# A change to a kernel

A Trainium2 kernel in raw Bass. Each change is traced through the code before it is run; then its result is given, and at the end why.

## The inputs

From the reference program:

~~~python
kernel_name = 'mk_flamingo_gated_d1_seqx_r8_348f5e'
~~~

The reference program's inputs, by name, type and shape:

~~~text
x: float32 [8, 128, 256]
ctx_2048: float32 [8, 128, 256]
g_xattn: float32 [1]
g_ffn: float32 [1]
L0_xattn_ssm_kernel: float32 [16, 256]
L0_xattn_D: float32 [16]
L0_ffn_router_w: float32 [256, 8]
L0_ffn_router_b: float32 [8]
L0_ffn_expert_w: float32 [8, 256, 256]
L0_ffn_expert_b: float32 [8, 256]
L0_ffn_out_w: float32 [256, 256]
L0_ffn_out_b: float32 [256]
~~~

## The kernel

This version passes the check below. Parts that the changes do not touch are left out, as marked.

~~~python
from contextlib import ExitStack
import concourse.bass as bass
from concourse import mybir
F32 = mybir.dt.float32
F32R = mybir.dt.float32r
U32 = mybir.dt.uint32
ALU = mybir.AluOpType
ACT = mybir.ActivationFunctionType
P = 128
HD = 8
HB = HD // 2
EPS = 1e-5
RING = 4
SLOTS = 6
RAW = 4
LOADS = 4
TOEP = ((0, 1), (1, 3), (4, 4), (8, 4), (12, 4))
BY_VECTOR = (0, 13, 18, 23, 28)
FOLDED = (2, 4)
WARM_UP = (12, 1, 6, 1, 5, 5)
SUMS = (16, 18, 19, 21)
ZTS = (27, 29, 30, 31)
ROUTER_SPLIT = 27
X_SCALES, X1_SCALES = 13, 27
ROUTER_REL = 15
WREL = (17, 21, 27)
RAW_SPLITS = (0, 1, 3, 5, 7)
LATE_SUMS = (1, 2, 3, 4)
LATE_ZTS = (10, 10, 12, 12)
LATE_ROUTE = 13
PROJECTION_SPLIT = 6
MIXED = (13, 15, 19, 21, 23, 25, 29)
PROJECTED = 5
def flamingo_kernel(nc, x, ctx_in, g_xattn, g_ffn, ssm_kernel, ssm_d, router_w, router_b, expert_w, expert_b,
                    out_w, out_b, out):
    B, S, L = x.shape
    H = ssm_kernel.shape[0]
    E = expert_w.shape[0]
    C = L // P
    G = 2
    BG = B // G
    CB = C * BG
    ND = HB * HD
    NP = ND + HB
    HX = HD + HB - 1
    BL = B // LOADS
    EP = E // 2
    assert S == P and H * HD == P and L == C * P and C == 2 and E * 4 * L * 4 <= 16 * 2048
    with ExitStack() as stack:
        def sb(name, shape, dt=F32):
            return stack.enter_context(nc.sbuf_tensor(name, shape, dt))
        def sem(name):
            return stack.enter_context(nc.semaphore(name))
        x_t = sb("x_t", [P, B * L])
        ctx_t = sb("ctx_t", [P, B * L])
        q_t = sb("q_t", [P, B * L])
        ctxT_t = sb("ctxT_t", [P, G * H * HX * CB])
        qT_t = sb("qT_t", [P, G * H * HX * CB])
        kv_t = sb("kv_t", [P, SLOTS * CB * NP])
        toep_t = sb("toep_t", [P, H * L])
        zq_t = sb("zq_t", [P, G * CB * HD * P])
        w_hi_t = sb("w_hi_t", [P, C * E * L], F32R)
# ... lines 63 to 72 left out
        obias = sb("obias", [P, L])
        rw_t = sb("rw_t", [P, C * E])
        rwlast = sb("rwlast", [P, E])
        rw_hi = sb("rw_hi", [P, C * E], F32R)
# ... lines 77 to 100 left out
        scratch = nc.dram_tensor("kpad_dram", [H, L + P], F32, kind="Internal").ap()
        xv = x_t[:, :].rearrange("p (b l) -> p b l", b=B)
        cv = ctx_t[:, :].rearrange("p (b l) -> p b l", b=B)
        qv = q_t[:, :].rearrange("p (b l) -> p b l", b=B)
# ... lines 105 to 113 left out
        zT_lo = zT_lo_t[:, :].rearrange("p (b c n) -> p b c n", b=B, c=C)
        raw = ctx_t[:, :].rearrange("p (r c n) -> p r c n", r=RAW, c=C)
        wlast = wlast_t[:, :].rearrange("p (e n) -> p e n", e=E)
        mix = mix_t[:, :].rearrange("p (s n) -> p s n", s=BG)
        taps, kpad = mix_t[0:H, 0:L], mix_t[0:H, L:2 * L + P]
# ... lines 119 to 124 left out
        lgT_sb = qT_t[0:E, 0:BG * P]
        rw = rw_t[:, :].rearrange("p (c n) -> p c n", c=C)
        topiv = topi[:, :].rearrange("p (b e) -> p b e", b=BG)
        tops = top[:, :].rearrange("p (b e) -> p b e", b=BG)
# ... lines 129 to 131 left out
        ring = [stack.enter_context(nc.psum_tensor(f"ring{i}", [P, 512], F32)) for i in range(RING)]
        red = [stack.enter_context(nc.psum_tensor(f"red{i}", [P, 512], F32)) for i in range(2)]
        zbank = stack.enter_context(nc.psum_tensor("zbank", [P, 512], F32))
        obank = stack.enter_context(nc.psum_tensor("obank", [P, 512], F32))
# ... lines 136 to 145 left out
        x_in = [sem(f"x_in{i}") for i in range(LOADS)]
        x_rows_in = [sem(f"x_rows_in{b}") for b in range(B)]
        toeplitz_in = [sem(f"toeplitz_in{i}") for i in range(len(TOEP))]
        router_in = sem("router_in")
        router_bias_in = sem("router_bias_in")
        last_rows_in = sem("last_rows_in")
        weights_in = [sem(f"weights_in{i}") for i in range(E)]
        bias_in = [sem(f"bias_in{i}") for i in range(E)]
# ... lines 154 to 169 left out
        bias_added = sem("bias_added")
        context_transposed = sem("context_transposed")
        queries_transposed = sem("queries_transposed")
        convolved = sem("convolved")
# ... lines 174 to 197 left out
        dve_products_ready = sem("dve_products_ready")
        dve_folded = sem("dve_folded")
        row_stats_ready = sem("row_stats_ready")
        moments_ready = sem("moments_ready")
# ... lines 202 to 210 left out
        tops_copied = sem("tops_copied")
        gap_ready = sem("gap_ready")
        indices_ready = sem("indices_ready")
        gate_pair_ready = sem("gate_pair_ready")
        hits_ready = sem("hits_ready")
        gates_ready = sem("gates_ready")
        mixed_in = sem("mixed_in")
        out_weights_low_ready = sem("out_weights_low_ready")
        mixture_low_ready = sem("mixture_low_ready")
        y_ready = sem("y_ready")
        block = stack.enter_context(nc.Block())
        BLOCKS = [(b, k) for k in range(EP) for b in range(BG)] + [(b, k) for b in range(BG, B) for k in range(EP)]
        def due(schedule, n):
            return [i for i, at in enumerate(schedule) if at == n]
        def added(b, k):
            return 2 * BLOCKS.index((b, k)) + 2
        def rows(src, b0, n):
            return src[b0:b0 + n].rearrange("b s l -> s b l")
        def load(eng, dst, src, done, i):
            eng.dma_start(dst[:, BL * i:BL * (i + 1), :], rows(src, BL * i, BL)).then_inc(done[i], 16)
        def by_channel(src, b):
            return bass.AP(src.tensor, b * S * L, [[L, HD], [HD * L, H], [1, L]])
        def everywhere(src, offset, n):
            return bass.AP(src.tensor, offset, [[0, P], [1, n]])
        def backwards(tensor, width, offset):
            return bass.AP(tensor, offset + P - 1, [[width, P], [P, C], [-1, P]])
        def windows(tensor, g, h):
            return bass.AP(tensor, (g * H + h) * HX * CB, [[G * H * HX * CB, P], [CB, HB], [1, HD * CB]])
        def raw_weights(sp, e):
            if e >= RAW:
                sp.wait_ge(weights_high_ready, e - RAW + 1)
                sp.wait_ge(weights_low_ready, e - RAW + 1)
            sp.dma_start(raw[:, e % RAW], expert_w[e].rearrange("(c p) n -> p c n", c=C)).then_inc(weights_in[e], 16)
        def raw_bias(sp, e):
            sp.wait_ge(weights_in[e], 16)
            sp.dma_start(raw[P - 1:P, e % RAW, 1, :], expert_b[e:e + 1, :]).then_inc(bias_in[e], 16)
        @block.sync
        def _(sp):
            sp.dma_start(taps[:, :], ssm_kernel).then_inc(taps_in, 16)
            sp.dma_start(dcol[:, :], ssm_d.rearrange("(h a) -> h a", a=1)).then_inc(taps_in, 16)
            sp.wait_ge(taps_reversed, 1)
            sp.wait_ge(constants_ready, 1)
            sp.dma_start(scratch, kpad[:, :]).then_inc(scratch_written, 16)
            for i in range(2, LOADS):
                load(sp, cv, ctx_in, context_in, i)
            sp.wait_ge(scratch_written, 16)
            for i, (h, n) in enumerate(TOEP):
                src = bass.AP(scratch.tensor, h * (P + L), [[1, P], [P + L, n], [1, L]])
                sp.dma_start(toep[:, h:h + n, :], src).then_inc(toeplitz_in[i], 16)
            for i in range(2, LOADS):
                load(sp, xn, x, x_in, i)
            for b in range(B):
                sp.dma_start(xv[:, b, :], by_channel(x, b)).then_inc(x_rows_in[b], 16)
            sp.dma_start(wlast, bass.AP(expert_w.tensor, (L - 1) * L,
                                        [[0, P], [L * L, E], [1, L]])).then_inc(last_rows_in, 16)
            sp.dma_start(rw, router_w.rearrange("(c p) n -> p c n", c=C)).then_inc(router_in, 16)
            sp.dma_start(rwlast[:, :], everywhere(router_w, (L - 1) * E, E)).then_inc(router_in, 16)
            sp.dma_start(obias[:, :], everywhere(out_b, 0, L)).then_inc(out_bias_in, 16)
            sp.dma_start(ow, out_w.rearrange("(c p) n -> p c n", c=C)).then_inc(out_weights_in, 16)
            sp.wait_ge(router_in, 32)
            sp.dma_start(rw_t[P - 1:P, E:2 * E], router_b.rearrange("(a n) -> a n", a=1)).then_inc(router_bias_in, 16)
            sp.wait_ge(context_transposed, B // BL)
            for e in range(RAW):
                raw_weights(sp, e)
            for e in range(RAW):
                raw_bias(sp, e)
            raw_weights(sp, RAW)
            for e in range(RAW + 1, E):
                raw_weights(sp, e)
                raw_bias(sp, e - 1)
            raw_bias(sp, E - 1)
            for b in range(B):
                sp.wait_ge(y_ready, b + 1)
                sp.dma_start(by_channel(out, b), xv[:, b, :]).then_inc(results_out, 16)
            sp.wait_ge(results_out, 16 * B)
        def by_vector(n):
            return n in BY_VECTOR
        def products(eng, n, done):
            g, h = divmod(n, H)
            if n % H < 2:
                eng.wait_ge(context_evacuated, 4 * (g + 1))
            if n >= SLOTS:
                eng.wait_ge(convolved, n - SLOTS + 1)
            head = ctxT[:, g, h].rearrange("p i a -> p (i a)")
            dst = kv[:, n % SLOTS].rearrange("p n a -> p (n a)")
            eng.tensor_tensor(dst[:, 0:ND * CB].rearrange("p (d i) -> p d i", d=HB),
                              head[:, 0:HD * CB].unsqueeze(1).to_broadcast([P, HB, HD * CB]), windows(ctxT_t, g, h),
                              ALU.mult)
            eng.tensor_tensor(dst[:, ND * CB:NP * CB], head[:, 0:HB * CB], head[:, HB * CB:HD * CB],
                              ALU.mult).then_inc(done, 1)
        def fold(eng, g, i, done):
            eng.wait_ge(read_out, (g + 1) * H)
            terms = zq[:, g].rearrange("p i n a -> p i (n a)")
            eng.tensor_tensor(terms[:, i], terms[:, i], terms[:, HB + i], ALU.add).then_inc(done, 1)
        @block.gpsimd
        def _(pool):
            def inverse_std(n):
                pool.tensor_tensor(rstd[:, BG * n:BG * (n + 1)], vareps[:, BG * n:BG * (n + 1)], neghalf[:, :],
                                   ALU.pow).then_inc(inverse_std_ready, 1)
            def scales(n):
                own = slice(BG * n, BG * (n + 1))
                pool.wait_ge(squares_ready, BG * n)
                pool.tensor_scalar(vareps[:, own], sumsq[:, own], 1.0 / L, EPS, ALU.mult,
                                   ALU.add).then_inc(variances_ready, 1)
                pool.wait_ge(variances_ready, n)
                inverse_std(n)
                pool.wait_ge(inverse_std_ready, n + 1)
                scale = rstd[:, own]
                if n == 1:
                    pool.wait_ge(tanh_ready, 1)
                    scale = qscale[:, own]
                    pool.tensor_scalar(scale, rstd[:, own], tgains[:, 0:1], None,
                                       ALU.mult).then_inc(late_query_scales_ready, 1)
                    pool.wait_ge(late_query_scales_ready, 1)
                pool.tensor_tensor(shift[:, own], negmean[:, own], scale, ALU.mult).then_inc(shifts_ready, 1)
            def relative(e):
                if e == 0:
                    pool.wait_ge(last_rows_in, 16)
                pool.wait_ge(bias_in[e], 16)
                r = e % RAW
                pool.tensor_tensor(raw[:, r, 0, :], raw[:, r, 0, :], wlast[:, e, :], ALU.subtract)
                pool.tensor_tensor(raw[0:P - 1, r, 1, :], raw[0:P - 1, r, 1, :], wlast[0:P - 1, e, :],
                                   ALU.subtract).then_inc(weights_relative, 1)
            def weights_low(e):
                pool.wait_ge(weights_high_ready, e + 1)
                pool.tensor_tensor(w_lo[:, :, e, :], raw[:, e % RAW], w_hi[:, :, e, :].bitcast(F32),
                                   ALU.subtract).then_inc(weights_low_ready, 1)
            pool.memset(kpad[:, L:L + P], 0.0).then_inc(constants_ready, 1)
            pool.memset(ident[:, :], 0.0).then_inc(zeroed, 1)
            pool.wait_ge(zeroed, 1)
            pool.affine_select(out=ident[:, :], in_=ident[:, :], compare_op=ALU.not_equal, fill=1.0, base=0,
                               pattern=[[-1, P]], channel_multiplier=1).then_inc(identity_ready, 1)
            pool.memset(neghalf[:, :], -0.5).then_inc(zeroed, 1)
            pool.iota(eids[:, :], pattern=[[1, E]], base=0, channel_multiplier=0,
                      allow_small_or_imprecise_dtypes=True).then_inc(constants_ready, 1)
            pool.wait_ge(zeroed, 2)
            for n in range(2 * H):
                if not by_vector(n):
                    products(pool, n, pool_products_ready)
                if n == 1:
                    pool.wait_ge(first_variances_ready, 1)
                    inverse_std(0)
                if n == X_SCALES:
                    scales(1)
                if n == ROUTER_REL:
                    pool.wait_ge(router_bias_in, 16)
                    pool.tensor_tensor(rw[:, 0], rw[:, 0], rwlast[:, :], ALU.subtract)
                    pool.tensor_tensor(rw[0:P - 1, 1], rw[0:P - 1, 1], rwlast[0:P - 1, :],
                                       ALU.subtract).then_inc(router_relative, 1)
                for i in due(WREL, n):
                    relative(i)
                for i in due(WREL, n - 2):
                    weights_low(i)
                if n == ZTS[0] - 1:
                    pool.wait_ge(queries_transposed, LOADS)
                    pool.memset(qv[:, :, L - 1:L], 1.0).then_inc(ones_ready, 1)
                if n == X1_SCALES:
                    scales(2)
            first = len(WREL)
            relative(first)
            relative(first + 1)
            fold(pool, 1, 2, pool_folded)
            weights_low(first)
            fold(pool, 1, 3, pool_folded)
            weights_low(first + 1)
            relative(first + 2)
            weights_low(first + 2)
            scales(3)
            for e in range(first + 3, E):
                relative(e)
                weights_low(e)
            for b in range(B):
                if b == 0:
                    pool.wait_ge(bias_scaled, 1)
                pool.wait_ge(z_ready, b + 1)
                pool.tensor_tensor(xv[:, b, :], xv[:, b, :], obias[:, :], ALU.add).then_inc(bias_added, 1)
        @block.scalar
        def _(act):
            act.preload_act_table(ACT.Gelu_apprx_tanh)
            for i in range(2):
                load(act, cv, ctx_in, context_in, i)
            for i in range(2):
                load(act, xn, x, x_in, i)
            act.dma_start(gains[:, 0:1], everywhere(g_xattn, 0, 1)).then_inc(gains_in, 16)
            act.dma_start(gains[:, 1:2], everywhere(g_ffn, 0, 1)).then_inc(gains_in, 16)
            def evacuate(dst, banks, ready, g, c, done):
                act.wait_ge(ready, (g + 1) * BG // BL)
                src = banks[c][:, :].rearrange("p (h i b) -> p h i b", h=H, i=HD)
                own = dst[:, g, :, :, BG * c:BG * (c + 1)]
                act.activation(own[:, :, 0:HD], src, ACT.Copy).then_inc(done, 1)
                act.activation(own[:, :, HD:HX], src[:, :, 0:HX - HD], ACT.Copy).then_inc(done, 1)
            def statistics(n):
                b, calls = n % B, n - BG
                if n >= B:
                    act.wait_ge(x1_ready, b + 1)
                elif b % BL == 0:
                    act.wait_ge(x_in[b // BL], 16)
                rows = xv if n >= B else xn
                act.activation(junk[:, 0:L], rows[:, b, :], ACT.Identity, scale=-1.0 / L,
                               accum_out=negmean[:, n:n + 1]).then_inc(means_ready, 1)
                act.wait_ge(means_ready, calls + 1)
                if calls:
                    act.wait_ge(squares_ready, calls)
                act.activation(junk[:, L:2 * L], rows[:, b, :], ACT.Square, bias=negmean[:, n:n + 1],
                               accum_out=sumsq[:, n:n + 1]).then_inc(squares_ready, 1)
            def queries(i):
                act.wait_ge(shifts_ready, 1)
                for b in range(BL * i, BL * (i + 1)):
                    act.activation(backwards(q_t, B * L, b * L), xn[:, b, :].rearrange("p (c n) -> p c n", c=C),
                                   ACT.Identity, scale=qscale[:, b:b + 1],
                                   bias=shift[:, b:b + 1]).then_inc(late_queries_ready, 1)
            def split_weights(e):
                act.wait_ge(weights_relative, e + 1)
                act.activation(w_hi[:, :, e, :], raw[:, e % RAW], ACT.Copy).then_inc(weights_high_ready, 1)
            def projection_high():
                act.wait_ge(out_weights_in, 16)
                act.activation(ow_hi_t[:, :], ow_t[:, :], ACT.Copy).then_inc(out_weights_high_ready, 1)
            def normalise(b):
                if b % BG == 0:
                    act.wait_ge(shifts_ready, 2 + b // BG)
                    act.wait_ge(ones_ready, 1)
                act.activation(qv[:, b, 0:L - 1], xv[:, b, 0:L - 1], ACT.Identity, scale=rstd[:, B + b:B + b + 1],
                               bias=shift[:, B + b:B + b + 1]).then_inc(z_ready, 1)
            def z_high(b):
                act.wait_ge(zT_ready, b + 1)
                act.activation(zT_hi[:, b].rearrange("p c n -> p (c n)"), zbanks[b % 2][:, 0:L],
                               ACT.Copy).then_inc(z_high_ready, 1)
            def route(g):
                act.wait_ge(logits_ready, g + 1)
                act.activation(lgT_sb[:, :], red[0][0:E, :], ACT.Copy).then_inc(logits_evacuated, 1)
            def half_gains():
                act.wait_ge(tanh_ready, 1)
                act.activation(halfg[:, 0:1], tgains[:, 1:2], ACT.Copy, scale=0.5).then_inc(half_gains_ready, 1)
                act.activation(halfg[:, 1:2], tgains[:, 1:2], ACT.Copy, scale=-0.5).then_inc(half_gains_ready, 1)
            def scale_bias():
                act.wait_ge(out_bias_in, 16)
                act.activation(obias[:, :], obias[:, :], ACT.Identity, scale=tgains[:, 1:2]).then_inc(bias_scaled, 1)
            def route_gates(g):
                act.wait_ge(gap_ready, g + 1)
                act.activation(tgap[:, :], gap[:, :], ACT.Tanh, scale=0.5).then_inc(gap_tanh_ready, 1)
                act.wait_ge(gap_tanh_ready, g + 1)
                act.wait_ge(half_gains_ready, 2)
                if g:
                    act.wait_ge(gates_ready, g)
                for k in range(2):
                    act.activation(gate2[:, BG * k:BG * (k + 1)], tgap[:, :], ACT.Identity, scale=halfg[:, k:k + 1],
                                   bias=halfg[:, 0:1]).then_inc(gate_pair_ready, 1)
            def activate(n):
                for e, m in ((0, 1), (1, 1)) if n == len(BLOCKS) - 1 else ((0, 2),):
                    act.wait_ge(experts_ready, n + e + 1)
                    y = ring[(n + e) % RING][:, 0:L * m]
                    act.activation(y, y, ACT.Gelu_apprx_tanh).then_inc(gelu_ready, 1)
            def mixed(b):
                act.wait_ge(mixture_transposed, b + 1)
                if b >= 2:
                    act.wait_ge(projected, b - 1)
                act.activation(mixT_hi[:, b % 2], obank[:, 0:C * P], ACT.Copy).then_inc(mixture_high_ready, 1)
            for c in range(C):
                evacuate(ctxT, red, context_transposed, 0, c, context_evacuated)
            act.wait_ge(gains_in, 32)
            act.activation(tgains[:, :], gains[:, :], ACT.Tanh).then_inc(tanh_ready, 1)
            half_gains()
            for c in range(C):
                evacuate(ctxT, red, context_transposed, 1, c, context_evacuated)
            evacuate(qT, (zbank, obank), queries_transposed, 0, 0, act_queries_evacuated)
            for b in range(BG, B):
                statistics(b)
            for i in range(2, LOADS):
                queries(i)
            for c in range(C):
                evacuate(qT, (zbank, obank), queries_transposed, 1, c, act_queries_evacuated)
            split_weights(0)
            split_weights(1)
            statistics(B)
            statistics(B + 1)
            split_weights(2)
            statistics(B + 2)
            statistics(B + 3)
            normalise(0)
            normalise(1)
            for b in range(BG):
                z_high(b)
                if b + 2 < BG:
                    normalise(b + 2)
            route(0)
            scale_bias()
            projection_high()
            for j, (b, k) in enumerate(BLOCKS):
                activate(j)
                for i in due(LATE_SUMS[1:], j):
                    statistics(B + BG + i + 1)
                for i in due(RAW_SPLITS, j):
                    split_weights(len(WREL) + i)
                if j == 1:
                    route_gates(0)
                    statistics(B + BG)
                if j == LATE_ZTS[0] - 2:
                    normalise(BG)
                    normalise(BG + 1)
                if j == LATE_ZTS[0] - 1:
                    normalise(BG + 2)
                    normalise(BG + 3)
                for i in due(LATE_ZTS, j):
                    z_high(BG + i)
                if j == LATE_ROUTE:
                    route(1)
                if j == LATE_ROUTE + 2:
                    route_gates(1)
                for i in due(MIXED, j):
                    mixed(i)
            act.wait_ge(mixture_transposed, B)
            act.activation(last_mixT[:, 0:P], obank[:, 0:P], ACT.Copy).then_inc(mixture_high_ready, 1)
        @block.tensor
        def _(pe):
            pe.wait_ge(identity_ready, 1)
            def warm_up(n, bank):
                for _ in range(n):
                    pe.transpose(bank[:, 0:P], ident[:, :], ident[:, :])
            def transposed(src, banks, produced, i):
                for c in range(C):
                    for b in range(BL * i, BL * (i + 1)):
                        last = pe.transpose(banks[c][:, :].rearrange("p (n b) -> p n b", b=BG)[:, :, b % BG],
                                            src[:, b, P * c:P * (c + 1)], ident[:, :])
                last.then_inc(produced, 1)
            def context(i):
                pe.wait_ge(context_in[i], 16)
                if i >= 2:
                    pe.wait_ge(context_evacuated, 4)
                transposed(cv, red, context_transposed, i)
            def queries(i):
                if i < 2:
                    pe.wait_ge(first_queries_ready, BL * (i + 1))
                else:
                    pe.wait_ge(late_queries_ready, BL * (i - 1))
                if i >= 2:
                    pe.wait_ge(act_queries_evacuated, 2)
                    pe.wait_ge(dve_queries_evacuated, 2)
                transposed(qv, (zbank, obank), queries_transposed, i)
            def ring_free(n):
                last = n - RING
                if last >= 2 * H:
                    pe.wait_ge(mixed_in, 2 * (last - 2 * H + 1))
                elif last >= 0:
                    pe.wait_ge(read_out, last + 1)
            def convolve(n):
                g, h = divmod(n, H)
                for i, (first, _) in enumerate(TOEP):
                    if n == first:
                        pe.wait_ge(toeplitz_in[i], 16)
                if by_vector(n):
                    pe.wait_ge(dve_products_ready, BY_VECTOR.index(n) + 1)
                else:
                    pe.wait_ge(pool_products_ready, n + 1 - sum(by_vector(m) for m in range(n)))
                ring_free(n)
                y = ring[n % RING][:, 0:NP * CB].rearrange("p (n a) -> p n a", a=CB)
                src = kv[:, n % SLOTS]
                first, second = slice(0, BG), slice(BG, CB)
                within, past = toep[:, h, P:2 * P], toep[:, h, 0:P]
                pe.matmul(y[:, :, first], within, src[:, :, first], start=True, stop=True)
                pe.matmul(y[:, :, second], past, src[:, :, first], start=True, stop=False)
                pe.matmul(y[:, :, second], within, src[:, :, second], start=False, stop=True).then_inc(convolved, 1)
            def sum_channels(b):
                g = b // BG
                if b % BG == 0:
                    pe.wait_ge(read_out, (g + 1) * H)
                if b >= 2:
                    pe.wait_ge(x1_ready, b - 1)
                if b == BG:
                    pe.wait_ge(logits_evacuated, 1)
                if b == BG + 1:
                    pe.wait_ge(indices_ready, 1)
                pe.wait_ge(dve_folded, (2, 4)[g])
                if g:
                    pe.wait_ge(pool_folded, 2)
                slots = [i for i in range(HD) if not HB <= i < HB + FOLDED[g]]
                for c in range(C):
                    for i in slots:
                        last = pe.matmul(red[b % 2][:, P * c:P * (c + 1)], zq[:, g, i, :, BG * c + b % BG], ident[:, :],
                                         is_transpose=True, start=(i == 0), stop=(i == slots[-1]))
                last.then_inc(summed, 1)
            def z_transposed(b):
                pe.wait_ge(z_ready, b + 1)
                if b >= 2:
                    pe.wait_ge(z_low_ready, b - 1)
                if b == BG:
                    pe.wait_ge(gates_ready, 1)
                for c in range(C):
                    last = pe.transpose(zbanks[b % 2][:, P * c:P * (c + 1)], qv[:, b, P * c:P * (c + 1)], ident[:, :])
                last.then_inc(zT_ready, 1)
            def route_logits(g):
                pe.wait_ge(router_split_ready, 2)
                pe.wait_ge(z_low_ready, BG * (g + 1))
                pe.wait_ge(x1_ready, BG * (g + 1))
                own = slice(BG * g, BG * (g + 1))
                for c in range(C):
                    for n, (w, z) in enumerate(((rw_hi, zT_hi), (rw_hi, zT_lo), (rw_lo, zT_hi))):
                        last = pe.matmul(red[0][0:E, :], w[:, E * c:E * (c + 1)], z[:, own, c, :],
                                         start=(c == 0 and n == 0), stop=(c == C - 1 and n == 2))
                last.then_inc(logits_ready, 1)
            def route_rows(g):
                pe.wait_ge(logits_evacuated, g + 1)
                for b in range(BG):
                    last = pe.transpose(red[1][:, E * b:E * (b + 1)], lgT_sb[:, P * b:P * (b + 1)], ident[0:E, 0:E])
                last.then_inc(logit_rows_ready, 1)
            def experts(n, b, k):
                ring_free(2 * H + n)
                h = ring[n % RING]
                if b == 0:
                    pe.wait_ge(weights_low_ready, 2 * k + 2)
                for e, m in ((0, 1), (1, 1)) if n == len(BLOCKS) - 1 else ((0, 2),):
                    if e:
                        h = ring[(n + 1) % RING]
# ... lines 623 to 632 left out
            def mix_transposed(b):
                pe.wait_ge(mixed_in, added(b, EP - 1))
                if b:
                    pe.wait_ge(mixture_low_ready, b)
                else:
                    pe.wait_ge(act_queries_evacuated, LOADS - 1)
                for c in range(C):
                    last = pe.transpose(obank[:, P * c:P * (c + 1)], mix[:, b % BG, P * c:P * (c + 1)], ident[:, :])
                last.then_inc(mixture_transposed, 1)
            def last_mixture():
                pe.wait_ge(mixture_low_ready, B - 1)
                for c in range(C):
                    pe.wait_ge(mixed_in, 2 * len(BLOCKS) + c)
                    pe.transpose((obank, red[1])[c][:, 0:P], mix[:, (B - 1) % BG, P * c:P * (c + 1)],
                                 ident[:, :]).then_inc(mixture_transposed, 1)
                pe.wait_ge(y_ready, B - 1)
                pe.wait_ge(mixture_high_ready, B)
                pe.matmul(zbank[:, 0:L], last_mixT[:, 0:P], ow[:, 0, :], start=True, stop=False)
                pe.wait_ge(mixture_low_ready, B)
                pe.matmul(zbank[:, 0:L], last_mixT[:, P:2 * P], ow[:, 1, :], start=False,
                          stop=True).then_inc(projected, 1)
# ... lines 654 to 670 left out
            for n in range(2 * H):
# ... lines 672 to 677 left out
                if n == 15:
                    queries(3)
                for i in due(SUMS, n):
                    sum_channels(i)
                for i in due(ZTS, n):
                    z_transposed(i)
            route_logits(0)
            for j, (b, k) in enumerate(BLOCKS):
                experts(j, b, k)
                for i in due(LATE_SUMS, j):
                    sum_channels(BG + i)
                for i in due(LATE_ZTS, j):
                    z_transposed(BG + i)
                if j == 0:
# ... lines 692 to 694 left out
                if j == LATE_ROUTE + 1:
                    route_rows(1)
                for i in due(MIXED, j - PROJECTED):
                    project(i)
                for i in due(MIXED, j):
                    mix_transposed(i)
            project(B - 2)
# ... lines 702 to 704 left out
        def _(dve):
            def statistics(b):
                dve.bn_stats(stats[:, 6 * b:6 * (b + 1)], xn[:, b, :]).then_inc(row_stats_ready, 1)
                dve.wait_ge(row_stats_ready, b + 1)
                dve.bn_aggr(mvv[:, b, :], stats[:, 6 * b:6 * (b + 1)]).then_inc(moments_ready, 1)
            def query_scales():
                dve.wait_ge(inverse_std_ready, 1)
                dve.wait_ge(tanh_ready, 1)
                dve.tensor_scalar(qscale[:, 0:BG], rstd[:, 0:BG], tgains[:, 0:1], None,
                                  ALU.mult).then_inc(first_query_scales_ready, 1)
            def evacuate_queries():
                dve.wait_ge(queries_transposed, 2)
                src = obank[:, :].rearrange("p (h i b) -> p h i b", h=H, i=HD)
                own = qT[:, 0, :, :, BG:CB]
                dve.tensor_copy(own[:, :, 0:HD], src).then_inc(dve_queries_evacuated, 1)
                dve.tensor_copy(own[:, :, HD:HX], src[:, :, 0:HX - HD]).then_inc(dve_queries_evacuated, 1)
            def queries(i):
                dve.wait_ge(first_query_scales_ready, 1)
                for b in range(BL * i, BL * (i + 1)):
                    dve.tensor_scalar(backwards(q_t, B * L, b * L), xn[:, b, :].rearrange("p (c n) -> p c n", c=C),
                                      mvv[:, b, 0:1], qscale[:, b:b + 1], ALU.subtract,
                                      ALU.mult).then_inc(first_queries_ready, 1)
            def query_products(n):
                g, h = divmod(n, H)
                if h == 0:
                    dve.wait_ge(act_queries_evacuated, 4 * g + 2)
                    dve.wait_ge(dve_queries_evacuated, 2)
                dve.wait_ge(convolved, n + 1)
                y = ring[n % RING][:, 0:NP * CB]
                pairs = y[:, 0:ND * CB].rearrange("p (d i a) -> p d i a", d=HB, i=HD)
                far = y[:, ND * CB:NP * CB].rearrange("p (i a) -> p i a", i=HB)
                q = qT[:, g, h]
                def terms(first, outer, inner, count):
                    at = (g * HD * P + h + first) * CB
                    return bass.AP(zq_t, at, [[G * CB * HD * P, P], *outer, [inner * CB, count], [1, CB]])
                dve.tensor_tensor(terms(HB * P, [[P * CB, HB]], H, HD), pairs,
                                  windows(qT_t, g, h).rearrange("p d (i a) -> p d i a", i=HD), ALU.mult)
                dve.tensor_tensor(terms(H, [[(P + H) * CB, HB - 1]], H, HD), pairs[:, 1:HB],
                                  q[:, 0:HD].unsqueeze(1).to_broadcast([P, HB - 1, HD, CB]), ALU.mult)
                dve.tensor_tensor(terms(0, [], P + H, HB), far, q[:, HB:HD], ALU.mult)
                dve.tensor_tensor(terms((HB - 1) * P + HB * H, [], H, HB), far, q[:, 0:HB],
                                  ALU.mult).then_inc(read_out, 1)
            def residual(b):
                dve.wait_ge(summed, b + 1)
                dve.wait_ge(x_rows_in[b], 16)
                row = xv[:, b, :].rearrange("p (c n) -> p c n", c=C)
                dve.tensor_tensor(row, backwards(red[b % 2], 512, 0), row, ALU.add).then_inc(x1_ready, 1)
            def z_low(b):
                dve.wait_ge(z_high_ready, b + 1)
                dve.tensor_tensor(zT_lo[:, b].rearrange("p c n -> p (c n)"), zbanks[b % 2][:, 0:L],
                                  zT_hi[:, b].rearrange("p c n -> p (c n)").bitcast(F32),
                                  ALU.subtract).then_inc(z_low_ready, 1)
            def projection_low():
                dve.wait_ge(out_weights_high_ready, 1)
                dve.tensor_tensor(ow_lo_t[:, :], ow_t[:, :], ow_hi_t[:, :].bitcast(F32),
                                  ALU.subtract).then_inc(out_weights_low_ready, 1)
            def mix_low(b):
                dve.wait_ge(mixture_high_ready, b + 1)
                dve.tensor_tensor(mixT_lo[:, b % 2], obank[:, 0:C * P], mixT_hi[:, b % 2].bitcast(F32),
                                  ALU.subtract).then_inc(mixture_low_ready, 1)
            def router_split():
                dve.wait_ge(router_relative, 1)
                dve.tensor_copy(rw_hi[:, :], rw_t[:, :]).then_inc(router_split_ready, 1)
                dve.wait_ge(router_split_ready, 1)
                dve.tensor_tensor(rw_lo[:, :], rw_t[:, :], rw_hi[:, :].bitcast(F32),
                                  ALU.subtract).then_inc(router_split_ready, 1)
            def choose(g):
                dve.wait_ge(logit_rows_ready, g + 1)
                for b in range(BG):
                    dve.max(topv[:, b, :], lgv[:, b, :]).then_inc(tops_ready, 1)
                dve.wait_ge(tops_ready, BG * (g + 1))
                dve.tensor_copy(tops, topv).then_inc(tops_copied, 1)
                dve.wait_ge(tops_copied, g + 1)
                if g:
                    dve.wait_ge(gap_tanh_ready, g)
                dve.tensor_tensor(gap[:, :], topv[:, :, 0], tops[:, :, 1], ALU.subtract).then_inc(gap_ready, 1)
                for b in range(BG):
                    last = dve.max_index(topiv[:, b, :], tops[:, b, :], lgv[:, b, :])
                last.then_inc(indices_ready, 1)
                dve.wait_ge(indices_ready, 3 * g + 1)
                dve.tensor_copy(topfv.rearrange("p k b -> p b k"), topiv[:, :, 0:2]).then_inc(indices_ready, 1)
                dve.wait_ge(indices_ready, 3 * g + 2)
                dve.tensor_tensor(hitv, eids[:, :].unsqueeze(1).unsqueeze(1).to_broadcast([P, 2, BG, E]),
                                  topfv.unsqueeze(3).to_broadcast([P, 2, BG, E]),
                                  ALU.is_equal).then_inc(indices_ready, 1)
            def weigh(g):
                dve.wait_ge(gate_pair_ready, 2 * g + 2)
                dve.wait_ge(indices_ready, 3 * g + 3)
                for k, weighed in enumerate((hitv[:, 0], lesser)):
                    dve.tensor_tensor(weighed, hitv[:, k],
                                      gate2[:, BG * k:BG * (k + 1)].unsqueeze(2).to_broadcast([P, BG, E]),
                                      ALU.mult).then_inc(hits_ready, 1)
                dve.wait_ge(hits_ready, 2 * g + 2)
                dve.tensor_tensor(gates[:, BG * g:BG * (g + 1), :], hitv[:, 0], lesser,
                                  ALU.add).then_inc(gates_ready, 1)
            def accumulate(n, b, k):
                dve.wait_ge(gelu_ready, n + 1)
                if k == 0 and b % BG == 0:
                    dve.wait_ge(gates_ready, b // BG + 1)
                if k == 0 and b >= BG:
                    dve.wait_ge(mixture_transposed, b - BG + 1)
                acc = mix[:, b % BG, :]
                for e in range(2):
                    gate = gates[:, b, 2 * k + e:2 * k + e + 1]
                    if n == len(BLOCKS) - 1 and e == 1:
                        dve.wait_ge(gelu_ready, n + 2)
                        dve.wait_ge(mixed_in, 2 * n + 1)
                        for c in range(C):
                            half = acc[:, P * c:P * (c + 1)]
                            dve.scalar_tensor_tensor(out=half, in0=ring[(n + 1) % RING][:, P * c:P * (c + 1)],
                                                     scalar=gate, in1=half, op0=ALU.mult, op1=ALU.add).then_inc(mixed_in, 1)
                    elif k == 0 and e == 0:
                        dve.tensor_scalar(acc, ring[n % RING][:, 0:L], gate, None, ALU.mult).then_inc(mixed_in, 1)
                    else:
                        dve.wait_ge(mixed_in, 2 * n + 1 if e else added(b, k - 1))
                        dve.scalar_tensor_tensor(out=acc, in0=ring[n % RING][:, L * e:L * (e + 1)], scalar=gate,
                                                 in1=acc, op0=ALU.mult, op1=ALU.add).then_inc(mixed_in, 1)
            def finish(b):
                dve.wait_ge(projected, b + 1)
                dve.wait_ge(bias_added, b + 1)
                dve.tensor_tensor(xv[:, b, :], zbank[:, 0:L], xv[:, b, :], ALU.add).then_inc(y_ready, 1)
            dve.wait_ge(taps_in, 32)
            dve.tensor_copy(kpad[:, 0:L - 1], bass.AP(mix_t, L - 1, [[BG * L, H], [-1, L - 1]]))
            dve.tensor_tensor(kpad[:, L - 1:L], taps[:, 0:1], dcol[:, :], ALU.add).then_inc(taps_reversed, 1)
            for b in range(BG):
                if b % BL == 0:
                    dve.wait_ge(x_in[b // BL], 16)
                statistics(b)
            dve.wait_ge(moments_ready, BG)
            dve.tensor_scalar(vareps[:, 0:BG], mvv[:, :, 1], EPS, None, ALU.add).then_inc(first_variances_ready, 1)
            products(dve, 0, dve_products_ready)
            query_scales()
            queries(0)
            queries(1)
            evacuate_queries()
            for n in range(2 * H):
                if by_vector(n + 3):
                    products(dve, n + 3, dve_products_ready)
                query_products(n)
                if n == H - 1:
                    for i in range(FOLDED[0]):
                        fold(dve, 0, i, dve_folded)
                if n == ROUTER_SPLIT:
                    router_split()
                for i in due(SUMS, n - 1):
                    residual(i)
                for i in due(ZTS, n):
                    z_low(i)
            for i in range(2):
                fold(dve, 1, i, dve_folded)
            choose(0)
            weigh(0)
            for j, (b, k) in enumerate(BLOCKS):
                if j == LATE_SUMS[0]:
                    residual(BG)
                if j == PROJECTION_SPLIT:
                    projection_low()
                for i in due(LATE_SUMS[1:], j):
                    residual(BG + i + 1)
                for i in due(LATE_ZTS, j):
                    z_low(BG + i)
                accumulate(j, b, k)
                if j == LATE_ROUTE + 1:
                    choose(1)
                if j == LATE_ROUTE + 2:
                    weigh(1)
                for i in due(MIXED, j - PROJECTED):
                    finish(i)
                for i in due(MIXED, j):
                    mix_low(i)
            finish(B - 2)
            dve.wait_ge(mixture_transposed, B + 1)
            dve.tensor_copy(last_mixT[:, P:2 * P], red[1][:, 0:P]).then_inc(mixture_low_ready, 1)
            finish(B - 1)
_INS = ["x", "ctx_2048", "g_xattn", "g_ffn", "L0_xattn_ssm_kernel", "L0_xattn_D", "L0_ffn_router_w", "L0_ffn_router_b",
        "L0_ffn_expert_w", "L0_ffn_expert_b", "L0_ffn_out_w", "L0_ffn_out_b"]
def kernel(**inputs):
    import numpy as _np
    import concourse.bacc as _bacc
    from concourse import mybir as _mybir
    from concourse.bass_utils import run_bass_kernel_spmd as _run
    nc = _bacc.Bacc("TRN2", target_bir_lowering=False, num_devices=1)
    arrays, args = {}, []
    for name in _INS:
        a = _np.ascontiguousarray(inputs[name])
        arrays[f"in_{name}"] = a
        args.append(nc.dram_tensor(f"in_{name}", a.shape, _mybir.dt.from_np(a.dtype), kind="ExternalInput").ap())
    shape = inputs["x"].shape
    args.append(nc.dram_tensor("out_0", shape, _mybir.dt.float32, kind="ExternalOutput").ap())
    flamingo_kernel(nc, *args)
    r = _run(nc, [arrays], core_ids=[0])
    return r.results[0]["out_0"]
~~~

## The check

Each version is built for the chip and then run in the instruction-level simulator with its race detector on. The run must end, and the outputs must be finite and agree with the reference within bounds. A version can fail by a data race, a semaphore race, a deadlock, NaN or inf, wrong values, a read of memory that it has not written, or a refusal by the build. The simulator fills memory that was never written with NaN and refuses most reads of bytes that still belong to an earlier tile. The race detector takes semaphore waits and drains, with what follows from them, as order. Queue order serves between TensorE's matmuls and transposes, except in the row-tile case below; on another engine it does not order a compute instruction's write after an earlier compute instruction's read, whatever the distance. It also counts as data races, when nothing orders them, two engines on one PSUM bank and 32-partition quadrant, reads included; two matmuls from different row tiles of one tiling mode into one bank and quadrant; and two Pool instructions in which different Q7 cores both read or both write the same 16 partitions, the cores being counted from each operand's start partition. A wait on an engine's compute instruction covers its earlier compute instructions. Most reads of SBUF or PSUM bytes last written under another tensor's name are refused, padding included.

## Change 1, to the kernel above

~~~diff
--- before.py
+++ after.py
@@ -15,18 +15,19 @@
 RAW = 4
 LOADS = 4
 TOEP = ((0, 1), (1, 3), (4, 4), (8, 4), (12, 4))
-BY_VECTOR = (0, 13, 18, 23, 28)
-FOLDED = (2, 4)
+BY_VECTOR = (0, 9, 14, 19, 24)
+FOLDED = (0, 4)
 WARM_UP = (12, 1, 6, 1, 5, 5)
-SUMS = (16, 18, 19, 21)
-ZTS = (27, 29, 30, 31)
-ROUTER_SPLIT = 27
-X_SCALES, X1_SCALES = 13, 27
+SUMS = (18, 20, 22, 24)
+ZTS = (31, 31, 31, 31)
+ROUTER_SPLIT = 21
+X_SCALES, X1_SCALES = 12, 31
 ROUTER_REL = 15
-WREL = (17, 21, 27)
+WREL = (13, 17, 21)
+EARLY = 3
 RAW_SPLITS = (0, 1, 3, 5, 7)
-LATE_SUMS = (1, 2, 3, 4)
-LATE_ZTS = (10, 10, 12, 12)
+LATE_SUMS = (3, 4, 5, 6)
+LATE_ZTS = (11, 11, 12, 12)
 LATE_ROUTE = 13
 PROJECTION_SPLIT = 6
 MIXED = (13, 15, 19, 21, 23, 25, 29)
@@ -241,6 +242,9 @@
                 sp.wait_ge(weights_high_ready, e - RAW + 1)
                 sp.wait_ge(weights_low_ready, e - RAW + 1)
             sp.dma_start(raw[:, e % RAW], expert_w[e].rearrange("(c p) n -> p c n", c=C)).then_inc(weights_in[e], 16)
+        def last_rows(sp, e, n):
+            src = bass.AP(expert_w.tensor, e * L * L + (L - 1) * L, [[0, P], [L * L, n], [1, L]])
+            sp.dma_start(wlast[:, e:e + n, :], src).then_inc(last_rows_in, 16)
         def raw_bias(sp, e):
             sp.wait_ge(weights_in[e], 16)
             sp.dma_start(raw[P - 1:P, e % RAW, 1, :], expert_b[e:e + 1, :]).then_inc(bias_in[e], 16)
@@ -259,23 +263,25 @@
                 sp.dma_start(toep[:, h:h + n, :], src).then_inc(toeplitz_in[i], 16)
             for i in range(2, LOADS):
                 load(sp, xn, x, x_in, i)
-            for b in range(B):
-                sp.dma_start(xv[:, b, :], by_channel(x, b)).then_inc(x_rows_in[b], 16)
-            sp.dma_start(wlast, bass.AP(expert_w.tensor, (L - 1) * L,
-                                        [[0, P], [L * L, E], [1, L]])).then_inc(last_rows_in, 16)
+            last_rows(sp, 0, EARLY)
             sp.dma_start(rw, router_w.rearrange("(c p) n -> p c n", c=C)).then_inc(router_in, 16)
             sp.dma_start(rwlast[:, :], everywhere(router_w, (L - 1) * E, E)).then_inc(router_in, 16)
+            sp.wait_ge(context_transposed, B // BL)
+            for e in range(EARLY):
+                raw_weights(sp, e)
+            sp.wait_ge(router_in, 32)
+            sp.dma_start(rw_t[P - 1:P, E:2 * E], router_b.rearrange("(a n) -> a n", a=1)).then_inc(router_bias_in, 16)
+            for e in range(EARLY):
+                raw_bias(sp, e)
+            for b in range(BG):
+                sp.dma_start(xv[:, b, :], by_channel(x, b)).then_inc(x_rows_in[b], 16)
+            last_rows(sp, EARLY, E - EARLY)
             sp.dma_start(obias[:, :], everywhere(out_b, 0, L)).then_inc(out_bias_in, 16)
             sp.dma_start(ow, out_w.rearrange("(c p) n -> p c n", c=C)).then_inc(out_weights_in, 16)
-            sp.wait_ge(router_in, 32)
-            sp.dma_start(rw_t[P - 1:P, E:2 * E], router_b.rearrange("(a n) -> a n", a=1)).then_inc(router_bias_in, 16)
-            sp.wait_ge(context_transposed, B // BL)
-            for e in range(RAW):
-                raw_weights(sp, e)
-            for e in range(RAW):
-                raw_bias(sp, e)
-            raw_weights(sp, RAW)
-            for e in range(RAW + 1, E):
+            raw_weights(sp, EARLY)
+            for b in range(BG, B):
+                sp.dma_start(xv[:, b, :], by_channel(x, b)).then_inc(x_rows_in[b], 16)
+            for e in range(EARLY + 1, E):
                 raw_weights(sp, e)
                 raw_bias(sp, e - 1)
             raw_bias(sp, E - 1)
@@ -324,8 +330,7 @@
                     pool.wait_ge(late_query_scales_ready, 1)
                 pool.tensor_tensor(shift[:, own], negmean[:, own], scale, ALU.mult).then_inc(shifts_ready, 1)
             def relative(e):
-                if e == 0:
-                    pool.wait_ge(last_rows_in, 16)
+                pool.wait_ge(last_rows_in, 16 if e < EARLY else 32)
                 pool.wait_ge(bias_in[e], 16)
                 r = e % RAW
                 pool.tensor_tensor(raw[:, r, 0, :], raw[:, r, 0, :], wlast[:, e, :], ALU.subtract)
@@ -359,7 +364,7 @@
                                        ALU.subtract).then_inc(router_relative, 1)
                 for i in due(WREL, n):
                     relative(i)
-                for i in due(WREL, n - 2):
+                for i in due(WREL, n - 4):
                     weights_low(i)
                 if n == ZTS[0] - 1:
                     pool.wait_ge(queries_transposed, LOADS)
@@ -477,13 +482,13 @@
                 statistics(b)
             for i in range(2, LOADS):
                 queries(i)
+            split_weights(0)
             for c in range(C):
                 evacuate(qT, (zbank, obank), queries_transposed, 1, c, act_queries_evacuated)
-            split_weights(0)
             split_weights(1)
+            split_weights(2)
             statistics(B)
             statistics(B + 1)
-            split_weights(2)
             statistics(B + 2)
             statistics(B + 3)
             normalise(0)
@@ -497,13 +502,12 @@
             projection_high()
             for j, (b, k) in enumerate(BLOCKS):
                 activate(j)
-                for i in due(LATE_SUMS[1:], j):
-                    statistics(B + BG + i + 1)
+                for i in due(LATE_SUMS, j - 1):
+                    statistics(B + BG + i)
                 for i in due(RAW_SPLITS, j):
                     split_weights(len(WREL) + i)
                 if j == 1:
                     route_gates(0)
-                    statistics(B + BG)
                 if j == LATE_ZTS[0] - 2:
                     normalise(BG)
                     normalise(BG + 1)
@@ -579,8 +583,8 @@
                     pe.wait_ge(logits_evacuated, 1)
                 if b == BG + 1:
                     pe.wait_ge(indices_ready, 1)
-                pe.wait_ge(dve_folded, (2, 4)[g])
                 if g:
+                    pe.wait_ge(dve_folded, 2)
                     pe.wait_ge(pool_folded, 2)
                 slots = [i for i in range(HD) if not HB <= i < HB + FOLDED[g]]
                 for c in range(C):
@@ -841,26 +845,21 @@
                 if by_vector(n + 3):
                     products(dve, n + 3, dve_products_ready)
                 query_products(n)
-                if n == H - 1:
-                    for i in range(FOLDED[0]):
-                        fold(dve, 0, i, dve_folded)
                 if n == ROUTER_SPLIT:
                     router_split()
                 for i in due(SUMS, n - 1):
                     residual(i)
                 for i in due(ZTS, n):
                     z_low(i)
-            for i in range(2):
-                fold(dve, 1, i, dve_folded)
+            fold(dve, 1, 0, dve_folded)
             choose(0)
             weigh(0)
+            fold(dve, 1, 1, dve_folded)
             for j, (b, k) in enumerate(BLOCKS):
-                if j == LATE_SUMS[0]:
-                    residual(BG)
                 if j == PROJECTION_SPLIT:
                     projection_low()
-                for i in due(LATE_SUMS[1:], j):
-                    residual(BG + i + 1)
+                for i in due(LATE_SUMS, j - 1):
+                    residual(BG + i)
                 for i in due(LATE_ZTS, j):
                     z_low(BG + i)
                 accumulate(j, b, k)
~~~

### Trace

1. Hunks in order.
 - Constants: `BY_VECTOR`, `FOLDED`, `SUMS`, `ZTS`, `ROUTER_SPLIT`, the scale points, `WREL`, new `EARLY = 3`, `LATE_SUMS = (3, 4, 5, 6)`, `LATE_ZTS`. `RAW_SPLITS` is unchanged.
 - New `last_rows`: DMA into `wlast`, semaphore `last_rows_in`.
 - SP queue: two `last_rows` calls, weights and biases moved forward, x rows split.
 - `relative`: wait of 16 or 32 on `last_rows_in`.
 - Pool: `weights_low` four steps after `relative`.
 - Scalar: `split_weights(0)` and `split_weights(2)` move forward; late `statistics` at `LATE_SUMS` plus one.
 - Tensor: `dve_folded` wait only for g = 1, value 2.
 - Vector: group 0 folds removed, one group 1 fold after `weigh(0)`, late `residual` at `LATE_SUMS` plus one.

2. Sizes. `LATE_SUMS` has one entry per late batch, so BG = 4, B = 8, BL = 2. `WREL` plus `RAW_SPLITS` give 3 + 5 = 8 experts, so E = 8, EP = 4, and `BLOCKS` has 32 entries, matching the last `MIXED` entry 29. H = 16.

3. `BY_VECTOR`. Does a vector product read `ctxT` group 1 early? `products(19)` has h = 3, so it skips the `context_evacuated` wait. It waits for `convolved` 14. PE's `queries(2)` waits `act_queries_evacuated` 2, and Scalar raises that only after its group 1 context copies. The call of `queries(2)` is in left-out lines; it precedes the printed `queries(3)` at n = 15, but its exact trip is not shown. Products 24 come later. The slot reuse is held by `convolved` n-5 in every case: for n = 9 that is 4, for n = 24 it is 19.

4. `FOLDED[0] = 0`. For g = 0 the test `HB <= i < HB + 0` is never true, so all eight i are summed, from `start=(i == 0)` to stop at i = 7. No fold of group 0 remains, so each term is counted once, and `read_out` 16 covers the writes. For g = 1 the slots are 0 to 3; Vector folds 0 and 1 (`dve_folded` 2) and Pool folds 2 and 3. The counts agree.

5. Early sums. `sum_channels(0)` at n = 18 waits `read_out` 16; `residual(0)` runs on Vector at n = 19. `sum_channels(2)` at n = 22 needs `x1_ready` 1, and `sum_channels(3)` at n = 24 needs 2, given at n = 21. `convolve(24)` needs only `read_out` 21, so this moves. At n = 31 the four `z_transposed` calls alternate with `z_high` and `z_low`; `scales(2)` on Pool at n = 31 waits `squares_ready` 8, supplied by `statistics(8)` to `statistics(11)` after `residual(3)` at n = 25. No cycle here.

6. SP queue. `context_transposed` 4 needs only loads issued earlier. `raw_weights(3)` has no slot wait; `raw_weights(4)` needs high and low 1, from `split_weights(0)` after `relative(0)` at n = 13 and `weights_low(0)` at n = 17. `split_weights(0)` now precedes the group 1 query evacuation; it needs Pool n = 13, whose product waits `convolved` 8, which does not need that evacuation. `bias_in[3]` follows `raw_weights(4)`, and `relative(3)` runs after the Pool loop. SP is free so far.

7. `last_rows_in`. Can the wait for 16 be met by the wrong increments? Both DMAs add 16, and SP issues the second without a wait on `last_rows_in` itself and without hearing from Pool. The Trainium skill's DMA page says that two DMAs in flight on one semaphore can fill a count between them before the earlier one has landed, and that queue order does not order completion. So `wait_ge(last_rows_in, 16)` is tied to the first DMA only if SP's waits before the second call cover it. The intervening `router_in` and `weights_in` waits are on later DMAs of the same queue. If they did not cover the first DMA, this would be a semaphore hazard.

8. Late sums on Scalar. `for i in due(LATE_SUMS, j - 1): statistics(B + BG + i)` places `statistics(12)` at j = 4, 13 at j = 5, 14 at j = 6, 15 at j = 7. Before the change they stood at j = 1, 2, 3, 4. `RAW_SPLITS = (0, 1, 3, 5, 7)` places `split_weights(3)`, (4), (5), (6), (7) at j = 0, 1, 3, 5, 7.

9. Who feeds `split_weights(6)`? It executes `act.wait_ge(weights_relative, 7)`. Pool after its loop, with `first` = 3: `relative(3)`, `relative(4)`, fold, `weights_low(3)`, fold, `weights_low(4)`, `relative(5)`, `weights_low(5)`, `scales(3)`, then `relative(6)`. Each `relative` increments once, so the count stands at 6 when Pool reaches `scales(3)`.

10. What does `scales(3)` need? `pool.wait_ge(squares_ready, BG * n)` is 12. The increments are four from `statistics(4)` to (7), four from (8) to (11), then one for each late call. At Scalar j = 5 the order is `activate(5)`, `statistics(13)`, `split_weights(6)`. By then `squares_ready` is at most 10. The two remaining increments come from `statistics(14)` at j = 6 and `statistics(15)` at j = 7, behind the `split_weights(6)` wait on Scalar.

11. Can anything break this ring? `weights_relative` is incremented only in Pool's `relative`, and `squares_ready` only in Scalar's `statistics`. Pool waits for 12 with at most 10; Scalar waits for 7 with 6. Both streams are in program order, so neither passes its wait. With the old schedule, `statistics(15)` stood at j = 4, ahead of `split_weights(6)` at j = 5, which let Pool through. The cycle holds on every schedule that reaches it; the left-out bodies of `experts` and `project` cannot raise either count.

12. Other late places. `sum_channels(6)` at j = 5 needs `x1_ready` 5, given by `residual(4)` at Vector j = 4, after `accumulate(3)`; that closes. `fold(dve, 1, 1)` after `weigh(0)` needs `gate_pair_ready` from Scalar j = 1, and PE asks for `dve_folded` 2 only at j = 3; Scalar at j = 1 needs `experts_ready` 2 or 3 and `relative(4)`, both available.

13. Weighing. Step 7 leaves open a semaphore race that could be reported during the run. Steps 8 to 11 give a hang that no timing avoids: Pool at `scales(3)` and Scalar at `split_weights(6)`. The certain fault ranks first, so the forecast is that the run does not end, with the semaphore hazard as the runner-up.

Verdict before the run: it deadlocks (chance of passing: 3 in 100).

### Result

The version deadlocked.

~~~text
DeadlockException: Deadlock detected!
simulate(): machine quiescent with 36 timeline(s) still parked — deadlock:
  core 0 I-1021: parked on SemWait { wait: SyncWait { sync_type: semaphore, id: 206, ant_name: Some("mixed_in"), wait_mode: sem_ge_imm, wait_value: Some(14), wait_reg: None }, receive_overhead_ns: 29 }
  core 0 I-117: parked on SemWait { wait: SyncWait { sync_type: semaphore, id: 209, ant_name: Some("y_ready"), wait_mode: sem_ge_imm, wait_value: Some(1), wait_reg: None }, receive_overhead_ns: 0 }
  core 0 I-1615: parked on SemWait { wait: SyncWait { sync_type: semaphore, id: 184, ant_name: Some("gelu_ready"), wait_mode: sem_ge_imm, wait_value: Some(7), wait_reg: None }, receive_overhead_ns: 11 }
  core 0 I-286: parked on SemWait { wait: SyncWait { sync_type: semaphore, id: 174, ant_name: Some("squares_ready"), wait_mode: sem_ge_imm, wait_value: Some(12), wait_reg: None }, receive_overhead_ns: 35 }
~~~

## Trying a fix

Steps 8 to 11 found it: I-286 is `scales(3)`, parked on `squares_ready` 12, while `split_weights(6)` at j = 5 blocks statistics 14 and 15; `gelu_ready` 7 and `mixed_in` 14 follow. Splits 6 and 7 must come later. Step 7 gets an explicit SP wait too.

~~~diff
--- before.py
+++ after.py
@@ -26,5 +26,5 @@
 WREL = (13, 17, 21)
 EARLY = 3
-RAW_SPLITS = (0, 1, 3, 5, 7)
+RAW_SPLITS = (0, 1, 3, 7, 8)
 LATE_SUMS = (3, 4, 5, 6)
 LATE_ZTS = (11, 11, 12, 12)
@@ -276,4 +276,5 @@
             for b in range(BG):
                 sp.dma_start(xv[:, b, :], by_channel(x, b)).then_inc(x_rows_in[b], 16)
+            sp.wait_ge(last_rows_in, 16)
             last_rows(sp, EARLY, E - EARLY)
             sp.dma_start(obias[:, :], everywhere(out_b, 0, L)).then_inc(out_bias_in, 16)
~~~

At j = 7 `statistics(15)` precedes `split_weights(6)`, so Pool gets its 12. `experts(8)` needs six low parts, all made before `scales(3)`; `experts(12)` needs eight, the last after the split at j = 8. The new SP wait orders the second `last_rows_in` increment after the first, and the first DMA depends on nothing later. The remaining risk is a race in left-out lines or aliases that the hang hid; a pass is likely. Chance of passing: 83 in 100.

The patched version passed the check.

The run confirms that the hang is gone and that no further fault shows; it was not on a chip. The patch cures it. "Splits 6 and 7 must come later" is too strong: `relative(6)` placed before `scales(3)` would also break the ring, and split 7 could follow split 6 at j = 7. The patch moves splits 6 and 7 from j = 5 and 7 to j = 7 and 8. No run tested the SP wait alone.

## Why change 1 failed

Each in-order stream waited for an increment that lay behind the other's wait. The rule comes from the code: Pool's order puts `relative(6)` behind `scales(3)`, and Scalar's new order put the last two late `statistics` calls behind `split_weights(6)`. The original kernel was protected by running `statistics(15)` at j = 4, before that split at j = 5. A chip would hang too.

The trace in hindsight. Steps 8 to 11 decided it, and the message agrees: it names the wait for `squares_ready` 12. Scalar's own wait on `weights_relative` is not among the printed lines, but `gelu_ready` 7 still missing fits a Scalar stopped at j = 5.

Step 6 is false in "`context_transposed` 4 needs only loads issued earlier": `context(i)` for i >= 2 also waits `context_evacuated` 4, from Scalar. No cycle results. Step 5 is false in "`convolve(24)` needs only `read_out` 21": 24 is in `BY_VECTOR`, so it also waits `dve_products_ready` 5, which Vector gives at n = 21; again no cycle results. Step 12 is false in "Scalar at j = 1 needs `experts_ready` 2 or 3": `activate(1)` waits for 2.

Step 3 left the trip of `queries(2)` to unshown lines, and step 11's remark on `experts` and `project` rests on lines that are not shown. Step 7's hazard does not hold by the code: before the second `last_rows` SP waits for `router_in` 32, from later DMAs of the same queue over the same 16 SDMA engines, and each engine's increment lands after its earlier writes, the first `last_rows_in` increment included. In the patched version SP also waits for the first itself before it issues the second.

To carry over. When an increment is moved later in one engine's stream, list the waits that now stand before it there, and check whether what feeds those waits needs the moved increment, directly or through other engines.
